# A change to a kernel

A Trainium2 kernel in raw Bass. Each change is traced through the code before it is run; then its result is given, and at the end why.

## The inputs

From the reference program:

~~~python
kernel_name = 'mk_gnn_ffn_d2_gnn_r16_11a3be'
~~~

The reference program's inputs, by name, type and shape:

~~~text
x: float32 [3125, 256]
src: int32 [53125]
dst: int32 [53125]
L0_gnn_Wq: float32 [256, 256]
L0_gnn_bq: float32 [256]
L0_gnn_Wk: float32 [256, 256]
L0_gnn_bk: float32 [256]
L0_gnn_Wv: float32 [256, 256]
L0_gnn_bv: float32 [256]
L0_gnn_Wp: float32 [256, 256]
L0_gnn_bp: float32 [256]
L0_gnn_ln_g: float32 [256]
L0_gnn_ln_b: float32 [256]
L0_gnn_W1: float32 [1024, 256]
L0_gnn_b1: float32 [1024]
L0_gnn_W2: float32 [256, 1024]
L0_gnn_b2: float32 [256]
L0_ffn_Wg: float32 [256, 8]
L0_ffn_bg: float32 [8]
L0_ffn_W1: float32 [8, 256, 1024]
L0_ffn_b1: float32 [8, 1024]
L0_ffn_W2: float32 [8, 1024, 256]
L0_ffn_b2: float32 [8, 256]
L1_gnn_W1: float32 [256, 512]
L1_gnn_a_src1: float32 [4, 128]
L1_gnn_a_dst1: float32 [4, 128]
L1_gnn_b1: float32 [512]
L1_gnn_W2: float32 [512, 512]
L1_gnn_a_src2: float32 [4, 128]
L1_gnn_a_dst2: float32 [4, 128]
L1_gnn_b2: float32 [512]
L1_gnn_W3: float32 [512, 256]
L1_gnn_a_src3: float32 [1, 256]
L1_gnn_a_dst3: float32 [1, 256]
L1_gnn_b3: float32 [256]
L1_gnn_M1: float32 [256, 256]
L1_gnn_mb1: float32 [256]
L1_gnn_M2: float32 [256, 128]
L1_gnn_mb2: float32 [128]
L1_gnn_M3: float32 [128, 256]
L1_gnn_mb3: float32 [256]
L1_ffn_Wr: float32 [256, 8]
L1_ffn_br: float32 [8]
L1_ffn_ln_g: float32 [8, 256]
L1_ffn_ln_b: float32 [8, 256]
L1_ffn_W1: float32 [8, 256, 1024]
L1_ffn_b1: float32 [8, 1024]
L1_ffn_W2: float32 [8, 1024, 256]
L1_ffn_b2: float32 [8, 256]
~~~

## The kernel

This version passes the check below. Parts that the changes do not touch are left out, as marked.

~~~python
from contextlib import ExitStack
import numpy as np
import concourse.bass as bass
from concourse import mybir
F32, BF16, I32, U32 = mybir.dt.float32, mybir.dt.bfloat16, mybir.dt.int32, mybir.dt.uint32
ALU = mybir.AluOpType
ACT = mybir.ActivationFunctionType
AX = mybir.AxisListType
P = 128
N, C, EDGES = 3125, 256, 53125
TILES = -(-N // P)
LAST = N - (TILES - 1) * P
PAIRS = -(-EDGES // (2 * P))
ITEMS = PAIRS + TILES - 1
SUBS = 2 * ITEMS
SUBP = -(-SUBS // P) * P
BLK = SUBP // P
GB = PAIRS // 2
NOWHERE = 4000
BIG = 1.0e30
# ... lines 21 to 27 stand in the diff
    def __init__(self, eng, sem):
        self.eng, self.sem, self.base, self.local, self.per, self.start, self.turns = eng, sem, 0, 0, None, 0, 0
    def loop(self, turns, per):
        self.start, self.per, self.turns = self.base + self.local, per, turns
        return self
    def at(self, t):
        self.base, self.local = self.start + t * self.per, 0
    def over(self):
        self.base, self.local = self.start + self.turns * self.per, 0
    def mark(self, ins):
        self.local += 1
        assert self.per is None or self.local <= self.per or isinstance(self.base, int), "chain"
        ins.then_inc(self.sem, 1)
    def wait(self):
        self.eng.wait_ge(self.sem, self.base + self.local)
    def __call__(self, ins):
        self.mark(ins)
        self.wait()
    def full(self):
        assert self.local == self.per, (self.local, self.per)
def apart(ph, eng):
    eng.sem_inc(ph.passes, 1)
def ready(t, slots=2):
    return t + slots + 1
def free(t):
    return t + 1
def sweep(eng, n, step):
    with eng.Fori(0, n // 2) as i:
        step(2 * i, 0)
# ... lines 57 to 63 stand in the diff
        for j in order:
# ... lines 65 to 70 stand in the diff
        turn(2 * i, 0, n)
        turn(2 * i, 1, n)
    done = (n - depth) // 2 * 2
    for r in range(n - done):
        turn(done, r, n - done)
def ringed(eng, n, ring, steps):
    assert n % ring == 0
    depth = len(steps) - 1
    steps = [s if s else (lambda t, r, i: None) for s in steps]
    def turn(base, i, r, limit):
        for j, step in enumerate(steps):
            d = r + depth - j
            if d >= 0 and d < limit:
                step(base + d, d % ring, i + d // ring)
# ... lines 85 to 91 left out
class Kit:
    def __init__(self, nc, ctx, ins, out):
        self.nc, self.ctx, self.ins, self.out = nc, ctx, ins, out
        sb, dram = self.sb, self.dram
        self.ps = [ctx.enter_context(nc.psum_tensor(f"ps{i}", [P, 512], F32)) for i in range(8)]
        self.ident = sb("ident", [P, P], F32)
        self.ones = sb("ones", [P, P], F32)
        self.before = sb("before", [P, P], F32)
# ... lines 100 to 103 left out
        self.acc = sb("acc", [P, TILES, ACCW], F32)
# ... lines 105 to 108 left out
        self.is_last = sb("is_last", [P, SUBP], F32)
        self.dst_rows = dram("dst_rows", [SUBP, P], BF16)
        self.src_rows = dram("src_rows", [SUBP, P], BF16)
        self.key_rows = dram("key_rows", [SUBP + 1, P], F32)
        self.off_rows = dram("off_rows", [SUBP, P], F32)
# ... lines 114 to 121 stand in the diff
        return self.nc.dram_tensor(name, shape, dt, kind="Internal").ap()
class Phase:
    def __init__(self, k, name):
        self.k, self.name, self.ctx, self.sems = k, name, ExitStack(), []
        self.passes = self.sem("passes")
# ... lines 127 to 132 left out
    def sem(self, name):
        self.sems.append(self.k.nc.alloc_semaphore(name=f"{self.name}_{name}"))
        return self.sems[-1]
    def sb(self, name, shape, dt=F32):
        return self.ctx.enter_context(self.k.nc.sbuf_tensor(f"{self.name}_{name}", shape, dt))
    def block(self):
        return self.ctx.enter_context(self.k.nc.Block())
def wide(row):
    return row.rearrange("(a c) -> a c", a=1).to_broadcast([P, row.shape[0]])
def phase_constants(k, rstd, shift):
    nc = k.nc
    with Phase(k, "const") as ph:
        cleared, base, link = ph.sem("cleared"), ph.sem("base"), ph.sem("link")
# ... lines 146 to 171 left out
        def _(sp):
# ... lines 173 to 177 left out
            sp.dma_start(k.x[0:LAST, TILES - 1, :], k.ins["x"][(TILES - 1) * P:N, :]).then_inc(loaded[-1], 16)
            sp.wait_ge(loaded[-1], 32)
def phase_items(k):
    nc = k.nc
    tail = EDGES - (PAIRS - 1) * 2 * P
    with Phase(k, "items") as ph:
# ... lines 184 to 187 left out
        turn = ph.sb("turn", [P, 1])
# ... lines 189 to 201 left out
        fed, made, link, stored, rows_out = ph.sem("fed"), ph.sem("made"), ph.sem("link"), ph.sem("stored"), ph.sem("rows_out")
# ... lines 203 to 213 left out
        def _(sp):
# ... lines 215 to 222 left out
            for tab, pad in ((k.dst_rows, padb), (k.src_rows, padb), (k.off_rows, padf)):
                sp.dma_start(tab[SUBS:SUBP, :], pad[0:SUBP - SUBS, :]).then_inc(stored, 16)
            sp.dma_start(k.key_rows[SUBS:SUBP + 1, :], padf[0:SUBP + 1 - SUBS, :]).then_inc(stored, 16)
            sp.wait_ge(rows_out, 2)
            for b, (k0, m) in enumerate(kb):
                for tab, tile in ((k.dst_rows, off_b), (k.src_rows, lo_b), (k.off_rows, offs), (k.key_rows, keys)):
                    sp.dma_start(tab[2 * k0:2 * (k0 + m), :].rearrange("(g s) e -> g (s e)", s=2), tile[0:m, b, :]).then_inc(stored, 16)
            sp.wait_ge(stored, 16 * 12)
        @block.tensor
        def _(pe):
            pe.wait_ge(fed, 1)
            for b in range(2):
                mm = nc.tensor.matmul(k.ps[0][0:TILES - 1, 0:1], passed[0:GB, b, :], k.ones[0:GB, 0:1],
                                      start=(b == 0), stop=(b == 1))
            mm.then_inc(made, 1)
            pe.wait_ge(fed, 2)
            nc.tensor.matmul(k.ps[1][:, 0:ITEMS], k.ones[0:TILES - 1, :], stepped[0:TILES - 1, :], start=True, stop=True)
            for b, (k0, m) in enumerate(kb):
                mm = nc.tensor.matmul(k.ps[2 + b][0:m, 0:1], stepped[0:TILES - 1, k0:k0 + m], k.ones[0:TILES - 1, 0:1],
# ... lines 242 to 244 left out
            for a, arr in enumerate((dst, src)):
                for s in range(2):
                    for b in range(2):
                        mm = nc.tensor.matmul(k.ps[4 + 2 * a + s][:, 0:ITEMS], arr[0:GB, b, s * P:(s + 1) * P],
# ... lines 249 to 251 left out
            for a, arr in enumerate((dst, src)):
                for q, (k0, m) in enumerate(kb):
                    for b in range(2):
                        mm = nc.tensor.matmul(k.ps[[0, 1][a]][0:m, q * 256:q * 256 + 256], sel[0:GB, b, k0:k0 + m],
# ... lines 256 to 310 left out
        self.k, self.src, self.eps, self.rstd, self.shift = k, src, eps, rstd, shift
        self.stats, self.mv, self.both = ph.sb("stats", [P, 5, 6]), ph.sb("mv", [P, 5, 2]), ph.sb("both", [P, TILES, 2])
        self.var_ready, self.root_ready = ph.sem("var_ready"), ph.sem("root_ready")
    def tiles(self, v, c, t0):
        for j in range(5):
            c.mark(v.bn_stats(self.stats[:, j:j + 1, :], self.src[:, t0 + j:t0 + j + 1, 0:C]))
        c.wait()
        for j in range(5):
            c.mark(v.bn_aggr(self.both[:, t0 + j, :], self.stats[:, j, :]))
        c.wait()
# ... lines 321 to 333 left out
        link = ph.sem("link")
# ... lines 335 to 356 left out
def phase_dense(k, name, kb, outs, stage, per_stage, evac, per_evac, loads=(), sb=(), stores=(), exps=None, evac_act=None, ahead=None):
    nc = k.nc
    with Phase(k, name) as ph:
        ph.buf = {n: ph.sb(n, shape, dt) for n, shape, dt in sb}
# ... lines 361 to 363 left out
        staged, turned, copied, made, taken, act_taken = (
            ph.sem(s) for s in ("staged", "turned", "copied", "made", "taken", "act_taken"))
        link_s, link_e, stored = ph.sem("link_s"), ph.sem("link_e"), ph.sem("stored")
        ph.capped, ph.exped, ph.summed, ph.divided = (ph.sem(s) for s in ("capped", "exped", "summed", "divided"))
        pst = [k.ps[0], k.ps[1]]
        pso = [[k.ps[2 + s * len(outs) + j] for j in range(len(outs))] for s in range(2)]
# ... lines 370 to 372 left out
        def _(sp):
# ... lines 374 to 382 left out
            if stores:
                sp.wait_ge(stored, 16 * len(stores))
        @block.vector
        def _(dve):
            dve.sem_inc(staged, 2)
            dve.sem_inc(taken, 2)
            cs = Chain(dve, link_s).loop(TILES, per_stage)
            ce = Chain(dve, link_e).loop(TILES, per_evac)
            if loads:
                dve.wait_ge(loaded, 16 * len(loads))
            def stage_step(t, slot):
                dve.wait_ge(turned, free(t))
                cs.at(t)
                stage(ph, t, slot, staged_tile[:, slot, :], cs).then_inc(staged, 1)
                cs.full()
            def evac_step(t, slot):
                dve.wait_ge(made, ready(t))
                ce.at(t)
                evac(ph, t, slot, pso[slot], ce).then_inc(taken, 1)
                ce.full()
            ph.dve = dve
            if ahead:
                first, second = (lambda t, slot, f=f: f(ph, t, slot) for f in ahead)
# ... lines 406 to 409 left out
        def _(act):
            act.sem_inc(copied, 2)
            def copy_step(t, slot):
                act.wait_ge(turned, ready(t))
                act.wait_ge(made, free(t))
                nc.scalar.copy(turned_tile[:, slot, :], pst[slot][:, 0:kb * P]).then_inc(copied, 1)
# ... lines 416 to 418 left out
            def evac_step(t, slot):
                act.wait_ge(made, ready(t))
                evac_act(t, pso[slot]).then_inc(act_taken, 1)
# ... lines 422 to 425 left out
        def _(pe):
            pe.sem_inc(turned, 2)
            pe.sem_inc(made, 2)
            if loads:
                pe.wait_ge(loaded, 16 * len(loads))
            def turn_step(t, slot):
                pe.wait_ge(staged, ready(t))
                pe.wait_ge(copied, free(t))
                for b in range(kb):
                    mm = nc.tensor.transpose(pst[slot][:, b * P:(b + 1) * P], staged_tile[:, slot, b * P:(b + 1) * P],
                                             k.ident[:])
                mm.then_inc(turned, 1)
            def product_step(t, slot):
                pe.wait_ge(copied, ready(t))
                pe.wait_ge(taken, free(t))
                if evac_act:
                    pe.wait_ge(act_taken, free(t))
                for j, (w, width) in enumerate(outs):
                    wt = ph.buf[w] if isinstance(w, str) else w
                    for b in range(kb):
                        mm = nc.tensor.matmul(pso[slot][j][:, 0:width], turned_tile[:, slot, b * P:(b + 1) * P],
                                              wt[:, b, 0:width], start=(b == 0), stop=(b == kb - 1))
                mm.then_inc(made, 1)
# ... lines 449 to 451 left out
def stage_normed(k, src, rstd, shift):
    def stage(ph, t, slot, dst, c):
# ... lines 454 to 456 left out
def row(buf, t, a, b):
    return buf[:, bass.ds(t, 1), a:b].rearrange("p a c -> p (a c)")
# ... lines 459 to 463 left out
def phase_qkv(k, rstd, shift):
# ... lines 465 to 469 left out
    phase_dense(
        k, "qkv", 2, [("wq", C), ("wkv", 2 * C)], stage_normed(k, k.x, rstd, shift), 0, evac, 1,
        sb=[("wq", [P, 2, C], F32), ("wkv", [P, 2, 2 * C], F32), ("bq", [P, C], F32), ("bkv", [P, 2 * C], F32)],
        loads=[("wq", weights(a["L0_gnn_Wq"])), ("wkv", weights(a["L0_gnn_Wkv"])),
               ("bq", wide(a["L0_gnn_bq"])), ("bkv", wide(a["L0_gnn_bkv"]))],
        stores=tile_stores(k.kv_table, k.acc, 2 * C))
def load_batches(sp, used, credits, tables, row_in, between=lambda: None):
# ... lines 477 to 483 left out
        for slot in range(2):
            sp.wait_ge(used, i * 8 + (4 * slot + 4 + credits))
            load(2 * i + (2 + slot), slot)
def phase_attention_edges(k):
    nc = k.nc
    RING = 8
    S = 4
    W = C + HEADS0
    with Phase(k, "edges0") as ph:
        rows = ph.sb("rows", [P, RING, 2, 2 * C])
        index = ph.sb("index", [P, RING, 2], I32)
        dst_row = ph.sb("dst_row", [P, 2, 4 * 256], BF16)
        minus_p, one_col, warm = ph.sb("minus_p", [P, 1]), ph.sb("one_col", [P, 1]), ph.sb("warm", [P, 1])
        hot_t = ph.sb("hot_t", [P, S, 256])
        hot = ph.sb("hot", [P, S, 2 * P])
        prod = ph.sb("prod", [P, 2, 2 * C])
# ... lines 500 to 506 stand in the diff
        row_in = [ph.sem(f"row_in{s}") for s in range(2)]
        hot_t_made, q_made, multiplied, reduced, clipped, exped, hot_made, weighted, summed, added = (
            ph.sem(s) for s in ("hot_t_made", "q_made", "multiplied", "reduced", "clipped", "exped", "hot_made",
                                "weighted", "summed", "added"))
        link_a, link_h = ph.sem("link_a"), ph.sem("link_h")
        psq, pso = k.ps[0:S], k.ps[S:2 * S]
        block = ph.block()
        @block.sync
        def _(sp):
            def clear_routed():
                sp.wait_ge(consts, 3)
                for j in range(ZERO_DMAS):
                    sp.dma_start(k.routed_in[j * P * per:(j + 1) * P * per, :].rearrange("(p r) c -> p (r c)", p=P),
                                 zero[:]).then_inc(zero_in, 16)
            load_batches(sp, hot_t_made, S, [(k.dst_rows, dst_row)], row_in, clear_routed)
            sp.wait_ge(zero_in, 16 * ZERO_DMAS)
        @block.gpsimd
        def _(pool):
            def gather(t, r, i):
# ... lines 526 to 531 left out
                if isinstance(t, int) and t == 1:
                    nc.gpsimd.memset(k.acc[:, :, 0:W], 0.0).then_inc(cleared, 1)
# ... lines 534 to 539 left out
        def _(act):
# ... lines 541 to 543 left out
            def one_hot_t(t, r, i):
                act.wait_ge(row_in[r // 4], (i + 1) * 16)
                act.wait_ge(q_made, free(t))
                act.activation(hot_t[:, r % S, :], dst_row[:, r // 4, r % 4 * 256:(r % 4 + 1) * 256], ACT.Abs,
                               bias=minus_p[:, 0:1]).then_inc(link_a, 1)
# ... lines 549 to 551 left out
            def exps(t, r, i):
                act.wait_ge(clipped, ready(t, S))
                act.wait_ge(summed, free(t))
                act.activation(out_rows[:, r % S, :, C:W], score[:, r % S, :].rearrange("p (s h) -> p s h", s=2),
                               ACT.Exp).then_inc(exped, 1)
            def one_hot(t, r, i):
                for s in range(2):
                    last = act.activation(hot[:, r % S, s * P:(s + 1) * P], k.iota_row[:, 0:P], ACT.Abs,
                                          bias=k.dst_in[:, bass.ds(2 * t + s, 1)], scale=-1.0)
                last.then_inc(link_h, 1)
# ... lines 562 to 571 left out
        def _(pe):
            pe.sem_inc(q_made, S)
            pe.sem_inc(summed, S)
            def q_of_edges(t, r, i):
                n = pe.value_load(k.item_tile[0:1, bass.ds(t, 1)], min_val=0, max_val=TILES - 1)
                pe.wait_ge(hot_t_made, ready(t, S))
                pe.wait_ge(multiplied, free(t))
                for s in range(2):
                    mm = nc.tensor.matmul(psq[r % S][:, s * C:(s + 1) * C], hot_t[:, r % S, s * P:(s + 1) * P],
                                          row(k.h, n, 0, C), start=True, stop=True)
                mm.then_inc(q_made, 1)
            def sums(t, r, i):
                pe.wait_ge(weighted, ready(t, S))
                pe.wait_ge(exped, ready(t, S))
                pe.wait_ge(hot_made, ready(t, S))
                pe.wait_ge(added, free(t))
                for s in range(2):
                    mm = nc.tensor.matmul(pso[r % S][:, 0:W], hot[:, r % S, s * P:(s + 1) * P], out_rows[:, r % S, s, :],
                                          start=(s == 0), stop=(s == 1))
                mm.then_inc(summed, 1)
            ringed(pe, ITEMS, RING, [q_of_edges, None, None, None, None, sums])
        @block.vector
        def _(dve):
# ... lines 595 to 597 left out
            v.tensor_scalar(minus_p[:], k.iota_p[:], -1.0, None, ALU.mult).then_inc(consts, 1)
            for s in (multiplied, reduced, clipped, weighted, added):
                dve.sem_inc(s, S)
            def stage_index(t, r):
                v.tensor_copy(index[:, r, :], k.src_of[:, bass.ds(2 * t, 2)]).then_inc(indexed, 1)
            def multiply(t, r, i):
                dve.wait_ge(gathered[r], (i + 1) * 32)
                dve.wait_ge(q_made, ready(t, S))
                dve.wait_ge(reduced, t + S - 1)
                v.tensor_tensor(prod[:, r % 2, :], psq[r % S][:, 0:2 * C], rows[:, r, :, 0:C], ALU.mult).then_inc(multiplied, 1)
            def reduce(t, r, i):
                dve.wait_ge(multiplied, ready(t, S))
                dve.wait_ge(exped, free(t))
                v.tensor_reduce(score[:, r % S, :], prod[:, r % 2, :].rearrange("p (g d) -> p g d", d=HD0), AX.X, ALU.add
                                ).then_inc(reduced, 1)
            def clip(t, r, i):
                dve.wait_ge(reduced, ready(t, S))
                v.tensor_scalar(score[:, r % S, :], score[:, r % S, :], 10.0, -10.0, ALU.min, ALU.max).then_inc(clipped, 1)
            def weigh(t, r, i):
                dve.wait_ge(summed, free(t))
                dve.wait_ge(exped, ready(t, S))
# ... lines 619 to 622 left out
            def add(t, r, i):
                n = dve.value_load(k.item_tile[0:1, bass.ds(t, 1)], min_val=0, max_val=TILES - 1)
                dve.wait_ge(weighted, ready(t, S))
                stage_index(t + RING, r)
                dve.wait_ge(summed, ready(t, S))
# ... lines 628 to 636 left out
def phase_attention_out(k, rstd, shift):
    nc, a = k.nc, k.ins
    def stage(ph, t, slot, dst, c):
# ... lines 640 to 642 left out
        return v.tensor_tensor(dst.rearrange("p (h d) -> p h d", d=HD0),
                               row(k.acc, t, 0, C).rearrange("p (h d) -> p h d", d=HD0),
                               den[:, slot, :].rearrange("p (h o) -> p h o", o=1).to_broadcast([P, HEADS0, HD0]), ALU.mult)
    def evac(ph, t, slot, ps, c):
        v, feat = nc.vector, ph.buf["feat"]
        c(v.tensor_scalar(feat[:, slot, :], row(k.x, t, 0, C), rstd[:, bass.ds(t, 1)], shift[:, bass.ds(t, 1)],
                          ALU.mult, ALU.add))
        c(v.tensor_tensor(feat[:, slot, :], feat[:, slot, :], ph.buf["bp"][:], ALU.add))
        return v.tensor_tensor(row(k.h, t, 0, C), ps[0][:, 0:C], feat[:, slot, :], ALU.add)
    phase_dense(k, "proj", 2, [("wp", C)], stage, 2, evac, 2,
                sb=[("wp", [P, 2, C], F32), ("bp", [P, C], F32), ("den", [P, 2, HEADS0], F32), ("feat", [P, 2, C], F32)],
                loads=[("wp", weights(a["L0_gnn_Wp"])), ("bp", wide(a["L0_gnn_bp"]))])
# ... lines 655 to 743 stand in the diff
                sp.dma_start(dst, src).then_inc(f.weights_in, 16)
            sp.wait_ge(f.weights_in, 16 * len(loads))
# ... lines 746 to 775 stand in the diff
            return ctx.enter_context(k.nc.sbuf_tensor(f"{name}_{n}", shape, dt))
        self.logits = sb("logits", [P, TILES, EXPERTS], F32)
        self.share = sb("share", [P, TILES, 2], F32)
        self.place = sb("place", [P, TILES, 2], I32)
        self.expert = sb("expert", [P, 64], I32)
def phase_gate(k, name, r, wg, bg, rstd, shift):
    nc = k.nc
    def stage(ph, t, slot, dst, c):
        for d in (row(k.h, t, 0, C), dst):
            last = nc.vector.tensor_scalar(d, row(k.x, t, 0, C), rstd[:, bass.ds(t, 1)], shift[:, bass.ds(t, 1)],
                                           ALU.mult, ALU.add)
        return last
    def evac(ph, t, slot, ps, c):
        return nc.vector.tensor_tensor(row(r.logits, t, 0, EXPERTS), ps[0][:, 0:EXPERTS], ph.buf["bg"][:], ALU.add)
    phase_dense(k, name, 2, [("wg", EXPERTS)], stage, 0, evac, 0,
                sb=[("wg", [P, 2, EXPERTS], F32), ("bg", [P, EXPERTS], F32)],
                loads=[("wg", weights(wg)), ("bg", wide(bg))])
def phase_route(k, name, r):
    nc = k.nc
    TE = TILES * EXPERTS
    with Phase(k, name) as ph:
# ... lines 797 to 799 left out
        which = ph.sb("which", [P, TILES, 2])
        both, incl, pos, tmp = (ph.sb(n, [P, TILES, EXPERTS]) for n in ("both", "incl", "pos", "tmp"))
# ... lines 802 to 804 left out
        count, tiles_f, ends = (ph.sb(n, [P, EXPERTS]) for n in ("count", "tiles_f", "ends"))
        count_i = ph.sb("count_i", [P, EXPERTS], I32)
        placef = ph.sb("placef", [P, TILES, 2])
        of_tile = ph.sb("of_tile", [P, 2, 64])
        link, diff, exped, masked, counted, placed = (ph.sem(s) for s in ("link", "diff", "exped", "masked", "counted", "placed"))
# ... lines 810 to 822 left out
        def _(dve):
# ... lines 824 to 839 left out
            c(v.tensor_tensor(both[:], both[:], real[:].rearrange("p (t a) -> p t a", a=1).to_broadcast([P, TILES, EXPERTS]), ALU.mult))
# ... lines 841 to 845 left out
            v.tensor_tensor(r.share[:, :, 1], r1[:], e2[:], ALU.mult)
            dve.wait_ge(counted, 1)
            total = k.ps[1][:, 0:TE].rearrange("p (t e) -> p t e", e=EXPERTS)
            inner = k.ps[0][:, 0:TE].rearrange("p (t e) -> p t e", e=EXPERTS)
            dve.wait_ge(zeroed, 1)
            for e in range(EXPERTS):
                c.mark(v.tensor_tensor_scan(incl[:, :, e], total[:, :, e], zero[:, 0:TILES], 0.0, ALU.add, ALU.add))
# ... lines 853 to 865 stand in the diff
                c(v.tensor_reduce(placef[:, :, j], tmp[:], AX.X, ALU.add))
            c(v.tensor_copy(r.place[:], placef[:]))
            dve.sem_inc(placed, 1)
            c(v.tensor_scalar(of_tile[:, 0, :], k.iota_row[:, 0:64], ends[:, 0:1], None, ALU.is_ge))
            for e in range(1, EXPERTS - 1):
                c(v.scalar_tensor_tensor(of_tile[:, e % 2, :], k.iota_row[:, 0:64], ends[:, e:e + 1], of_tile[:, (e - 1) % 2, :],
                                         ALU.is_ge, ALU.add))
            v.tensor_copy(r.expert[:], of_tile[:, (EXPERTS - 2) % 2, :])
        @block.gpsimd
        def _(pool):
            pool.wait_ge(placed, 1)
            for t in range(TILES):
                m = P if t < TILES - 1 else LAST
                for j in range(2):
                    nc.gpsimd.indirect_dma_start(k.routed_in, bass.IndirectOffsetOnAxis(ap=r.place[0:m, t, j:j + 1], axis=0),
                                                 k.h[0:m, t, 0:C], None).then_inc(scattered, 16)
            pool.wait_ge(scattered, 16 * 2 * TILES)
# ... lines 883 to 944 stand in the diff
def phase_combine(k, name, r, rstd, shift, last):
    nc = k.nc
    RING = 8
    with Phase(k, name) as ph:
        got = ph.sb("got", [P, RING, C])
        gathered = [ph.sem(f"gathered{i}") for i in range(RING)]
        added, link, stored = ph.sem("added"), ph.sem("link"), ph.sem("stored")
        m = None if last else Moments(k, ph, k.x, 1e-5, rstd, shift)
        block = ph.block()
        steps = [(t, j) for t in range(TILES) for j in range(2)]
# ... lines 955 to 964 left out
        def _(dve):
            v, c = nc.vector, Chain(dve, link)
            for i, (t, j) in enumerate(steps):
# ... lines 968 to 971 left out
                v.scalar_tensor_tensor(k.x[0:m_, t, :], got[0:m_, i % RING, :], r.share[0:m_, t, j:j + 1], k.x[0:m_, t, :],
                                       ALU.mult, ALU.add).then_inc(added, 1)
# ... lines 974 to 983 left out
        def _(sp):
            if last:
                for g in range(TILES // 5):
                    n = 5 if g < TILES // 5 - 1 else 4
                    sp.wait_ge(added, 2 * (5 * g + n))
                    sp.dma_start(k.out[5 * g * P:(5 * g + n) * P, :].rearrange("(t p) c -> p t c", p=P),
                                 k.x[:, 5 * g:5 * g + n, :]).then_inc(stored, 16)
                sp.wait_ge(added, 2 * TILES)
                sp.dma_start(k.out[(TILES - 1) * P:N, :], k.x[0:LAST, TILES - 1, :]).then_inc(stored, 16)
                sp.wait_ge(stored, 16 * (TILES // 5 + 1))
# ... lines 994 to 1002 left out
        def sb(n, shape):
            return ctx.enter_context(k.nc.sbuf_tensor(f"span_{n}", shape, BF16))
# ... lines 1005 to 1007 left out
        self.tail = sb("tail", [P, BLK, P])
        self.in_item = sb("in_item", [P, BLK, P])
        self.carry = sb("carry", [4, SUBP + 1])
        self.down = sb("down", [4, SUBP])
        self.up = sb("up", [4, SUBP])
def phase_spans(k, s, layers):
    nc = k.nc
    flat, at, parts = k.h[:].rearrange("p t c -> p (t c)"), 0, []
    def take(*shape):
# ... lines 1017 to 1023 left out
    with Phase(k, "spans") as ph:
        key, off = ph.sb("key", [P, BLK, P]), ph.sb("off", [P, BLK, P])
        first_next = ph.sb("first_next", [P, BLK])
        first, last_ = ph.sb("first", [4, SUBP + 1]), ph.sb("last", [4, SUBP + 1])
        same, low = ph.sb("same", [P, BLK, P]), ph.sb("low", [P, BLK, P])
        loaded, link, flagged, turned = ph.sem("loaded"), ph.sem("link"), ph.sem("flagged"), ph.sem("turned")
# ... lines 1030 to 1032 left out
        def _(sp):
# ... lines 1034 to 1041 left out
            for w, vecs, _, wt, av in parts:
                sp.dma_start(wt, weights(w)).then_inc(w_loaded, 16)
                for i, vec in enumerate(vecs):
                    sp.dma_start(av[:, i, :], wide(vec.rearrange("h d -> (h d)"))).then_inc(w_loaded, 16)
# ... lines 1046 to 1048 left out
        def _(dve):
# ... lines 1050 to 1083 left out
            for w, (vec, _), wa, wt, av in parts:
                heads, width = vec.shape
# ... lines 1086 to 1104 left out
        self.rows = buf["shared"][:, 0:ring * 2 * self.W].rearrange("p (r s w) -> p r s w", s=2, w=self.W)
# ... lines 1106 to 1113 left out
def phase_gat_dense(k, g, kb, w, wa, ahead, stage, sb, loads):
    nc = k.nc
    H, D = g.H, g.D
# ... lines 1117 to 1129 left out
def phase_gat_scores(k, g):
    nc, H = k.nc, g.H
    RING = 8
    HT = H * TILES
    with Phase(k, f"gat{g.n}_scores") as ph:
        rows = ph.sb("rows", [P, 2, 2, 4 * 256], BF16)
# ... lines 1136 to 1142 left out
        hots, chosen, made, masked, picks, dst_taken, cut, link = (
            ph.sem(s) for s in ("hots", "chosen", "made", "masked", "picks", "dst_taken", "cut", "link"))
# ... lines 1145 to 1231 left out
        turned, masked, scanned, ends_in, carried, cins, passed, back_out, taken, shifted, exped, link = (
            ph.sem(n) for n in ("turned", "masked", "scanned", "ends_in", "carried", "cins", "passed", "back_out", "taken",
                                "shifted", "exped", "link"))
# ... lines 1235 to 1316 left out
def phase_gat_edges(k, g):
    nc, H, D = k.nc, g.H, g.D
    S = 4
    RING = 2 * S if H == 1 else S
# ... lines 1321 to 1323 left out
    B = g.W - A + H + 1
    with Phase(k, f"gat{g.n}_edges") as ph:
        rows = [g.rows[:, r] for r in range(RING)]
# ... lines 1327 to 1346 left out
            def scale(t, r, i):
                slot = r % S
                act.wait_ge(bare, ready(t, S))
                act.wait_ge(summed, free(t))
                for s in range(2):
                    for h in range(H - by_act, H):
                        last = act.mul(hot[:, slot, s, h, :], hot[:, slot, s, H, :],
                                       g.of_src[:, h, bass.ds(2 * t + s, 1)])
                last.then_inc(scaled, 1)
# ... lines 1356 to 1416 left out
        link, shifted, exped = ph.sem("link"), ph.sem("shifted"), ph.sem("exped")
# ... lines 1418 to 1444 left out
        v, part = nc.vector, ph.buf["part"]
# ... lines 1446 to 1461 left out
            last = v.scalar_tensor_tensor(ph.buf["part"][:, slot, h * D:(h + 1) * D], row(k.h, t, a, b), g.own[:, h, bass.ds(t, 1)],
                                          row(k.acc, t, a, b), ALU.mult, ALU.add)
        last.then_inc(ph.summed, 1)
    def divide(ph, t, slot):
        part = ph.buf["part"][:, slot, :]
# ... lines 1467 to 1478 left out
        return v.tensor_tensor(dst, ph.buf["part"][:, slot, :], ph.buf["neg"][:, slot, :], ALU.add)
# ... lines 1480 to 1508 left out
    heads, width = a["L1_gnn_a_src1"].shape
# ... lines 1510 to 1518 left out
        ahead, stage, sb, loads, kb = None, stage_normed(k, k.x, rstd, shift), [], [], C // P
# ... lines 1520 to 1531 left out
    rstd, shift = k.sb("rstd", [P, TILES], F32), k.sb("shift", [P, TILES], F32)
# ... lines 1533 to 1571 left out
~~~

## The check

Each version is built for the chip and then run in the instruction-level simulator with its race detector on. The run must end, and the outputs must be finite and agree with the reference within bounds. A version can fail by a data race, a semaphore race, a deadlock, NaN or inf, wrong values, a read of memory that it has not written, or a refusal by the build. The simulator fills memory that was never written with NaN and refuses most reads of bytes that still belong to an earlier tile. The race detector takes semaphore waits and drains, with what follows from them, as order. Queue order serves between TensorE's matmuls and transposes, except in the row-tile case below; on another engine it does not order a compute instruction's write after an earlier compute instruction's read, whatever the distance. It also counts as data races, when nothing orders them, two engines on one PSUM bank and 32-partition quadrant, reads included; two matmuls from different row tiles of one tiling mode into one bank and quadrant; and two Pool instructions in which different Q7 cores both read or both write the same 16 partitions, the cores being counted from each operand's start partition. A wait on an engine's compute instruction covers its earlier compute instructions. Most reads of SBUF or PSUM bytes last written under another tensor's name are refused, padding included.

## Change 1, to the kernel above

~~~diff
--- before.py
+++ after.py
@@ -21,7 +21,8 @@
 HEADS0, HD0 = 8, 32
 HID = 1024
 EXPERTS = 8
-SLOTS_X = (2 * N + EXPERTS * (P - 1)) // P
+GROUP = 2 * P
+SLOTS_X = (2 * N + EXPERTS * (GROUP - 1)) // GROUP
 TABW = 516
 ACCW = 524
 class Chain:
@@ -57,7 +58,7 @@
         step(2 * i + 1, 1)
     if n % 2:
         step(n - 1, 0)
-def staggered(eng, n, steps, order=None):
+def staggered(eng, n, steps, order=None, unrolled=False):
     depth = len(steps) - 1
     order = [j for j in order or range(len(steps)) if steps[j]]
     def turn(base, r, limit):
@@ -65,6 +66,10 @@
             d = r + depth - j
             if 0 <= d < limit:
                 steps[j](base + d, d % 2)
+    if unrolled:
+        for r in range(-depth, n):
+            turn(0, r, n)
+        return
     for r in range(-depth, 0):
         turn(0, r, n)
     with eng.Fori(0, (n - depth) // 2) as i:
@@ -114,8 +119,8 @@
         self.kv_table = dram("kv_table", [TILES * P, 512], F32)
         self.h_table = dram("h_table", [TILES * P, TABW], F32)
         self.h_table3 = dram("h_table3", [TILES * P, 257], F32)
-        self.routed_in = dram("routed_in", [SLOTS_X * P, C], F32)
-        self.routed_out = dram("routed_out", [SLOTS_X * P, C], F32)
+        self.routed_in = dram("routed_in", [SLOTS_X * GROUP, C], F32)
+        self.routed_out = dram("routed_out", [SLOTS_X * GROUP, C], F32)
     def sb(self, name, shape, dt):
         return self.ctx.enter_context(self.nc.sbuf_tensor(name, shape, dt))
     def dram(self, name, shape, dt):
@@ -500,7 +505,7 @@
         score = ph.sb("score", [P, S, 2 * HEADS0])
         out_rows = ph.sb("out_rows", [P, S, 2, W])
         per = 2
-        ZERO_DMAS = SLOTS_X // per
+        ZERO_DMAS = SLOTS_X * GROUP // (P * per)
         zero, zero_in = ph.sb("zero", [P, per * C]), ph.sem("zero_in")
         cleared, consts, indexed = ph.sem("cleared"), ph.sem("consts"), ph.sem("indexed")
         gathered = [ph.sem(f"gathered{r}") for r in range(RING)]
@@ -655,89 +660,105 @@
 class Ffn:
     def __init__(self, ph, sets):
         self.w1, self.w2 = ph.sb("w1", [P, sets, 2, HID]), ph.sb("w2", [P, sets, HID // P, C])
-        self.b1, self.b2 = ph.sb("b1", [P, sets, HID // P]), ph.sb("b2", [P, sets, C])
-        self.g, self.b = ph.sb("g", [P, sets, 2]), ph.sb("b", [P, sets, 2])
-        self.rows, self.turned = ph.sb("rows", [P, 2, C]), ph.sb("turned", [P, 2, 2, P])
-        self.hidden = ph.sb("hidden", [P, 2, HID // P, P])
+        self.b1 = ph.sb("b1", [P, EXPERTS, HID // P])
+        self.rows, self.turned = ph.sb("rows", [P, 2, 2, C]), ph.sb("turned", [P, 2, 2, GROUP])
+        self.hidden = ph.k.acc[:].rearrange("p t w -> p (t w)")[:, 0:2 * HID // P * GROUP].rearrange("p (s j n) -> p s j n", s=2, j=HID // P)
         self.rows_ready, self.turns, self.copies = ph.sem("rows_ready"), ph.sem("turns"), ph.sem("copies")
         self.ups, self.gelus, self.downs, self.taken = (ph.sem(s) for s in ("ups", "gelus", "downs", "taken"))
         self.rows_in, self.up_in, self.down_in = ([ph.sem(f"{n}{s}") for s in range(2)] for n in ("rows_in", "up_in", "down_in"))
         self.warm = ph.sb("warm", [P, 1])
-        self.weights_in = ph.sem("weights_in")
-def ffn_tensor(k, f, pe, n, wait_rows, wait_up, wait_down, multi):
+        self.weights_in, self.biases_turned = ph.sem("weights_in"), ph.sem("biases_turned")
+BANKS = HID // P // 2
+def ffn_tensor(k, f, pe, n, wait_rows, wait_up, wait_down, multi, tail=GROUP):
     nc = k.nc
-    pst, psh = [k.ps[0], k.ps[1]], [[k.ps[2], k.ps[3]], [k.ps[4], k.ps[5]]]
-    pso = [k.ps[6], k.ps[7]]
-    for s in (f.turns, f.ups, f.downs):
-        pe.sem_inc(s, 2)
+    pst, psh, pso = [k.ps[0], k.ps[1]], k.ps[2:2 + BANKS], [k.ps[6], k.ps[7]]
+    pe.sem_inc(f.turns, 2)
+    pe.sem_inc(f.downs, 2)
+    def width(t):
+        return tail if isinstance(t, int) and t == n - 1 else GROUP
     def turn(t, slot):
         wait_rows(pe, t, slot)
         pe.wait_ge(f.copies, free(t))
-        for b in range(2):
-            mm = nc.tensor.transpose(pst[slot][:, b * P:(b + 1) * P], f.rows[:, slot, b:C:2], k.ident[:])
+        for s in range(width(t) // P):
+            for b in range(2):
+                mm = nc.tensor.transpose(pst[slot][:, b * GROUP + s * P:b * GROUP + (s + 1) * P],
+                                         f.rows[:, slot, s, b:C:2], k.ident[:])
         mm.then_inc(f.turns, 1)
     def up(t, slot):
+        m = width(t)
         wait_up(pe, t, slot)
         pe.wait_ge(f.copies, ready(t))
-        pe.wait_ge(f.gelus, free(t))
         w = slot if multi else 0
-        for j in range(HID // P):
-            for b in range(2):
-                mm = nc.tensor.matmul(psh[slot][j // 4][:, (j % 4) * P:(j % 4 + 1) * P], f.w1[:, w, b, j:HID:HID // P],
-                                      f.turned[:, slot, b, :], start=(b == 0), stop=(b == 1))
-        mm.then_inc(f.ups, 1)
+        for q in range(BANKS):
+            pe.wait_ge(f.gelus, t * BANKS + q + 1)
+            for j in (2 * q, 2 * q + 1):
+                for b in range(2):
+                    mm = nc.tensor.matmul(psh[q][:, j % 2 * GROUP:j % 2 * GROUP + m], f.w1[:, w, b, j * P:(j + 1) * P],
+                                          f.turned[:, slot, b, 0:m], start=(b == 0), stop=(b == 1))
+            mm.then_inc(f.ups, 1)
     def down(t, slot):
         wait_down(pe, t, slot)
-        pe.wait_ge(f.gelus, ready(t))
+        pe.wait_ge(f.gelus, (t + 2) * BANKS)
         pe.wait_ge(f.taken, free(t))
         w = slot if multi else 0
-        for j in range(HID // P):
-            mm = nc.tensor.matmul(pso[slot][:, 0:C], f.hidden[:, slot, j, :], f.w2[:, w, j, :],
-                                  start=(j == 0), stop=(j == HID // P - 1))
+        for s in range(width(t) // P):
+            for j in range(HID // P):
+                mm = nc.tensor.matmul(pso[slot][:, s * C:(s + 1) * C], f.hidden[:, slot, j, s * P:(s + 1) * P],
+                                      f.w2[:, w, j, :], start=(j == 0), stop=(j == HID // P - 1))
         mm.then_inc(f.downs, 1)
-    staggered(pe, n, [turn, up, down])
-def turned_copy(k, f, dve, wait_up, multi, affine):
+    staggered(pe, n, [turn, up, down], unrolled=not multi)
+def turned_copy(k, f, dve, n, of, tail=GROUP):
     v = k.nc.vector
     dve.sem_inc(f.copies, 2)
     def copy(t, slot):
-        w = slot if multi else 0
-        wait_up(dve, t, slot)
+        m = tail if isinstance(t, int) and t == n - 1 else GROUP
         dve.wait_ge(f.turns, ready(t))
-        dve.wait_ge(f.ups, free(t))
+        dve.wait_ge(f.ups, t * BANKS)
         ps = k.ps[slot]
-        if affine:
+        if of:
+            scale, offset = of(t)
             for b in range(2):
-                last = v.tensor_scalar(f.turned[:, slot, b, :], ps[:, b * P:(b + 1) * P], f.g[:, w, b:b + 1],
-                                       f.b[:, w, b:b + 1], ALU.mult, ALU.add)
+                last = v.tensor_scalar(f.turned[:, slot, b, 0:m], ps[:, b * GROUP:b * GROUP + m], scale(b), offset(b),
+                                       ALU.mult, ALU.add)
         else:
-            last = v.tensor_copy(f.turned[:, slot, :, :], ps[:, 0:2 * P].rearrange("p (b n) -> p b n", b=2))
+            last = v.tensor_copy(f.turned[:, slot, :, 0:m], ps[:, 0:2 * GROUP].rearrange("p (b n) -> p b n", b=2)[:, :, 0:m])
         last.then_inc(f.copies, 1)
     return copy
-def ffn_scalar(k, f, act, n, wait_up, multi):
-    act.sem_inc(f.gelus, 2)
+def ffn_scalar(k, f, act, n, expert, tail=GROUP, unrolled=False):
+    act.sem_inc(f.gelus, BANKS)
+    act.sem_inc(f.ups, BANKS)
     def gelu(t, slot):
-        w = slot if multi else 0
-        wait_up(act, t, slot)
-        act.wait_ge(f.ups, ready(t))
+        m = tail if isinstance(t, int) and t == n - 1 else GROUP
+        e = expert(t)
         act.wait_ge(f.downs, free(t))
-        for j in range(HID // P):
-            last = act.activation(f.hidden[:, slot, j, :], k.ps[2 + 2 * slot + j // 4][:, (j % 4) * P:(j % 4 + 1) * P],
-                                  ACT.Gelu, bias=f.b1[:, w, j:j + 1])
-        last.then_inc(f.gelus, 1)
+        for q in range(BANKS):
+            act.wait_ge(f.ups, (t + 1) * BANKS + q + 1)
+            for j in (2 * q, 2 * q + 1):
+                last = act.activation(f.hidden[:, slot, j, 0:m], k.ps[2 + q][:, j % 2 * GROUP:j % 2 * GROUP + m],
+                                      ACT.Gelu, bias=e(j))
+            last.then_inc(f.gelus, 1)
     act.activation(f.warm[:], k.ones[:, 0:1], ACT.Gelu)
-    sweep(act, n, gelu)
+    if unrolled:
+        for t in range(n):
+            gelu(t, t % 2)
+    else:
+        sweep(act, n, gelu)
 def phase_node_ffn(k, rstd, shift):
     nc, a = k.nc, k.ins
+    groups, tail = -(-TILES // 2), P if TILES % 2 else GROUP
     with Phase(k, "ffn0") as ph:
         f = Ffn(ph, 1)
-        part = ph.sb("part", [P, 2, C])
+        part = ph.sb("part", [P, 2, 2, C])
+        ln_g, ln_b, b2 = ph.sb("g", [P, 2]), ph.sb("b", [P, 2]), ph.sb("b2", [P, C])
+        b1_rows = ph.sb("b1_rows", [HID // P, P])
         link = ph.sem("link")
         block = ph.block()
-        loads = [(f.w1[:, 0], a["L0_gnn_W1"].rearrange("(p b) n -> p b n", b=2)),
-                 (f.w2[:, 0], a["L0_gnn_W2"].rearrange("(p j) n -> p j n", p=P)),
-                 (f.b1[:, 0, :], a["L0_gnn_b1"].rearrange("(p j) -> p j", p=P)), (f.b2[:, 0, :], wide(a["L0_gnn_b2"])),
-                 (f.g[:, 0, :], a["L0_gnn_ln_g"].rearrange("(p b) -> p b", b=2)),
-                 (f.b[:, 0, :], a["L0_gnn_ln_b"].rearrange("(p b) -> p b", b=2))]
+        loads = [(b1_rows[:], a["L0_gnn_b1"].rearrange("(j q) -> j q", q=P)),
+                 (f.w1[:, 0], a["L0_gnn_W1"].rearrange("(p b) n -> p b n", b=2)),
+                 (f.w2[:, 0], a["L0_gnn_W2"].rearrange("(j q) n -> q j n", q=P)),
+                 (b2[:], wide(a["L0_gnn_b2"])),
+                 (ln_g[:], a["L0_gnn_ln_g"].rearrange("(p b) -> p b", b=2)),
+                 (ln_b[:], a["L0_gnn_ln_b"].rearrange("(p b) -> p b", b=2))]
         @block.sync
         def _(sp):
             for dst, src in loads:
@@ -746,30 +767,43 @@
         @block.tensor
         def _(pe):
             pe.wait_ge(f.weights_in, 16 * len(loads))
-            ffn_tensor(k, f, pe, TILES, lambda e, t, s: e.wait_ge(f.rows_ready, ready(t)),
-                       lambda e, t, s: None, lambda e, t, s: None, False)
+            nc.tensor.transpose(k.ps[7][:, 0:HID // P], b1_rows[:], k.ident[0:HID // P, 0:HID // P]).then_inc(f.biases_turned, 1)
+            pe.wait_ge(f.biases_turned, 2)
+            ffn_tensor(k, f, pe, groups, lambda e, t, s: e.wait_ge(f.rows_ready, ready(t)),
+                       lambda e, t, s: None, lambda e, t, s: None, False, tail)
         @block.scalar
         def _(act):
-            act.wait_ge(f.weights_in, 16 * len(loads))
-            ffn_scalar(k, f, act, TILES, lambda e, t, s: None, False)
+            act.wait_ge(f.biases_turned, 1)
+            act.copy(f.b1[:, 0, :], k.ps[7][:, 0:HID // P]).then_inc(f.biases_turned, 1)
+            act.wait_ge(f.biases_turned, 2)
+            ffn_scalar(k, f, act, groups, lambda t: lambda j: f.b1[:, 0, j:j + 1], tail, True)
         @block.vector
         def _(dve):
             v = nc.vector
             dve.sem_inc(f.rows_ready, 2)
             dve.sem_inc(f.taken, 2)
             dve.wait_ge(f.weights_in, 16 * len(loads))
-            c = Chain(dve, link).loop(TILES, 2)
+            c = Chain(dve, link).loop(groups, 2)
+            def tiles(t):
+                return tail // P if isinstance(t, int) and t == groups - 1 else 2
             def stage(t, slot):
                 dve.wait_ge(f.turns, free(t))
-                v.tensor_scalar(f.rows[:, slot, :], row(k.h, t, 0, C), rstd[:, bass.ds(t, 1)], shift[:, bass.ds(t, 1)],
-                                ALU.mult, ALU.add).then_inc(f.rows_ready, 1)
+                for s in range(tiles(t)):
+                    last = v.tensor_scalar(f.rows[:, slot, s, :], row(k.h, 2 * t + s, 0, C), rstd[:, bass.ds(2 * t + s, 1)],
+                                           shift[:, bass.ds(2 * t + s, 1)], ALU.mult, ALU.add)
+                last.then_inc(f.rows_ready, 1)
             def take(t, slot):
+                n = tiles(t)
                 c.at(t)
-                c(v.tensor_tensor(part[:, slot, :], row(k.h, t, 0, C), f.b2[:, 0, :], ALU.add))
+                c(v.tensor_tensor(part[:, slot, 0:n, :], k.h[:, bass.ds(2 * t, n), 0:C],
+                                  b2[:].rearrange("p (a c) -> p a c", a=1).to_broadcast([P, n, C]), ALU.add))
                 dve.wait_ge(f.downs, ready(t))
-                c(v.tensor_tensor(part[:, slot, :], part[:, slot, :], k.ps[6 + slot][:, 0:C], ALU.add))
-                v.tensor_tensor(row(k.x, t, 0, C), row(k.x, t, 0, C), part[:, slot, :], ALU.add).then_inc(f.taken, 1)
-            staggered(dve, TILES, [stage, turned_copy(k, f, dve, lambda e, t, s: None, False, True), None, take])
+                c(v.tensor_tensor(part[:, slot, 0:n, :], part[:, slot, 0:n, :],
+                                  k.ps[6 + slot][:, 0:n * C].rearrange("p (a c) -> p a c", c=C), ALU.add))
+                v.tensor_tensor(k.x[:, bass.ds(2 * t, n), :], k.x[:, bass.ds(2 * t, n), :], part[:, slot, 0:n, :], ALU.add
+                                ).then_inc(f.taken, 1)
+            of = lambda t: (lambda b: ln_g[:, b:b + 1], lambda b: ln_b[:, b:b + 1])
+            staggered(dve, groups, [stage, turned_copy(k, f, dve, groups, of, tail), None, take], unrolled=True)
 class Route:
     def __init__(self, k, ctx, name):
         def sb(n, shape, dt):
@@ -853,13 +887,13 @@
             c.wait()
             c(v.tensor_tensor(pos[:], incl[:], total, ALU.subtract))
             c(v.tensor_tensor(pos[:], pos[:], inner, ALU.add))
-            c(v.tensor_scalar(count[:], incl[:, TILES - 1, :], float(P - 1), None, ALU.add))
+            c(v.tensor_scalar(count[:], incl[:, TILES - 1, :], float(GROUP - 1), None, ALU.add))
             c(v.tensor_copy(count_i[:], count[:]))
-            c(v.tensor_scalar(count_i[:], count_i[:], 7, None, ALU.arith_shift_right))
+            c(v.tensor_scalar(count_i[:], count_i[:], 8, None, ALU.arith_shift_right))
             c(v.tensor_copy(tiles_f[:], count_i[:]))
             c(v.tensor_tensor_scan(ends[:], tiles_f[:], zero[:, 0:EXPERTS], 0.0, ALU.add, ALU.add))
             c(v.tensor_tensor(count[:], ends[:], tiles_f[:], ALU.subtract))
-            c(v.tensor_scalar(count[:], count[:], float(P), None, ALU.mult))
+            c(v.tensor_scalar(count[:], count[:], float(GROUP), None, ALU.mult))
             c(v.tensor_tensor(pos[:], pos[:], count[:].rearrange("p (a e) -> p a e", a=1).to_broadcast([P, TILES, EXPERTS]), ALU.add))
             for j in range(2):
                 c(v.tensor_tensor(tmp[:], pos[:], hot[:, j], ALU.mult))
@@ -883,62 +917,82 @@
 def phase_experts(k, name, r, prefix, norm):
     nc, a = k.nc, k.ins
     w = {n: a[f"{prefix}_{n}"] for n in ("W1", "b1", "W2", "b2")}
-    if norm:
-        w |= {n: a[f"{prefix}_{n}"] for n in ("ln_g", "ln_b")}
     with Phase(k, name) as ph:
         f = Ffn(ph, 2)
-        result = ph.sb("result", [P, 2, C])
+        result = ph.sb("result", [P, 2, 2, C])
+        b1_rows = ph.sb("b1_rows", [EXPERTS * HID // P, P])
+        b2 = ph.sb("b2", [P, EXPERTS, C])
+        scale, offset = ph.sb("scale", [P, EXPERTS, 2]), ph.sb("offset", [P, EXPERTS, 2])
         stored, drained = ph.sem("stored"), ph.sem("drained")
         block = ph.block()
-        up_dmas = 4 if norm else 2
+        smalls = 4 if norm else 2
         def rows_there(e, t, slot):
             e.wait_ge(f.rows_in[slot], (t // 2 + 1) * 16)
         def up_there(e, t, slot):
-            e.wait_ge(f.up_in[slot], (t // 2 + 1) * (16 * up_dmas))
+            e.wait_ge(f.up_in[slot], (t // 2 + 1) * 16)
         def down_there(e, t, slot):
-            e.wait_ge(f.down_in[slot], (t // 2 + 1) * 32)
+            e.wait_ge(f.down_in[slot], (t // 2 + 1) * 16)
+        def expert(eng, t):
+            return eng.value_load(r.expert[0:1, bass.ds(t, 1)], min_val=0, max_val=EXPERTS - 1)
         @block.sync
         def _(sp):
-            def expert(t):
-                return sp.value_load(r.expert[0:1, bass.ds(t, 1)], min_val=0, max_val=EXPERTS - 1)
+            sp.dma_start(b1_rows[:], w["b1"].rearrange("e (j q) -> (e j) q", q=P)).then_inc(f.weights_in, 16)
             def load_rows(t, slot):
                 sp.wait_ge(f.turns, free(t))
-                sp.dma_start(f.rows[:, slot, :], k.routed_in[bass.ds(t * P, P), :]).then_inc(f.rows_in[slot], 16)
+                sp.dma_start(f.rows[:, slot], k.routed_in[bass.ds(t * GROUP, GROUP), :].rearrange("(s p) c -> p s c", p=P)
+                             ).then_inc(f.rows_in[slot], 16)
+                if isinstance(t, int) and t == 0:
+                    sp.dma_start(b2[:], w["b2"].rearrange("(a e) c -> a e c", a=1).to_broadcast([P, EXPERTS, C])).then_inc(f.weights_in, 16)
+                    if norm:
+                        for tile, n_ in ((scale, "ln_g"), (offset, "ln_b")):
+                            sp.dma_start(tile[:], a[f"{prefix}_{n_}"].rearrange("e (p b) -> p e b", b=2)).then_inc(f.weights_in, 16)
             def load_up(t, slot):
-                n, s = expert(t), f.up_in[slot]
-                sp.wait_ge(f.gelus, free(t))
-                sp.dma_start(f.w1[:, slot], w["W1"][bass.ds(n, 1)].rearrange("a (p b) n -> p (a b) n", b=2)).then_inc(s, 16)
-                sp.dma_start(f.b1[:, slot, :], w["b1"][bass.ds(n, 1)].rearrange("a (p j) -> p (a j)", p=P)).then_inc(s, 16)
-                if norm:
-                    for tile, n_ in ((f.g, "ln_g"), (f.b, "ln_b")):
-                        sp.dma_start(tile[:, slot, :], w[n_][bass.ds(n, 1)].rearrange("a (p b) -> p (a b)", b=2)).then_inc(s, 16)
+                n = expert(sp, t)
+                sp.wait_ge(f.ups, t * BANKS)
+                sp.dma_start(f.w1[:, slot], w["W1"][bass.ds(n, 1)].rearrange("a (p b) n -> p (a b) n", b=2)).then_inc(f.up_in[slot], 16)
             def load_down(t, slot):
-                n, s = expert(t), f.down_in[slot]
-                sp.wait_ge(f.taken, free(t))
-                sp.dma_start(f.w2[:, slot], w["W2"][bass.ds(n, 1)].rearrange("a (p j) n -> p (a j) n", p=P)).then_inc(s, 16)
-                sp.dma_start(f.b2[:, slot, :], w["b2"][bass.ds(n, 1)].to_broadcast([P, C])).then_inc(s, 16)
+                n = expert(sp, t)
+                sp.wait_ge(f.downs, free(t))
+                sp.dma_start(f.w2[:, slot], w["W2"][bass.ds(n, 1)].rearrange("a (j q) n -> q (a j) n", q=P)).then_inc(f.down_in[slot], 16)
             staggered(sp, SLOTS_X, [load_rows, load_up, load_down])
         @block.tensor
         def _(pe):
+            pe.wait_ge(f.weights_in, 16 * smalls)
+            nc.tensor.transpose(k.ps[7][:, 0:EXPERTS * HID // P], b1_rows[:], k.ident[0:EXPERTS * HID // P, 0:EXPERTS * HID // P]
+                                ).then_inc(f.biases_turned, 1)
+            pe.wait_ge(f.biases_turned, 2)
             ffn_tensor(k, f, pe, SLOTS_X, rows_there, up_there, down_there, True)
         @block.scalar
         def _(act):
-            ffn_scalar(k, f, act, SLOTS_X, up_there, True)
+            act.wait_ge(f.biases_turned, 1)
+            act.copy(f.b1[:].rearrange("p e j -> p (e j)"), k.ps[7][:, 0:EXPERTS * HID // P]).then_inc(f.biases_turned, 1)
+            act.wait_ge(f.biases_turned, 2)
+            def bias(t):
+                n = expert(act, t)
+                return lambda j: f.b1[:, bass.ds(n, 1), j:j + 1].rearrange("p e j -> p (e j)")
+            ffn_scalar(k, f, act, SLOTS_X, bias)
         @block.vector
         def _(dve):
             dve.sem_inc(f.taken, 2)
+            dve.wait_ge(f.weights_in, 16 * smalls)
+            def affine(t):
+                n = expert(dve, t)
+                return (lambda b: scale[:, bass.ds(n, 1), b:b + 1].rearrange("p e b -> p (e b)"),
+                        lambda b: offset[:, bass.ds(n, 1), b:b + 1].rearrange("p e b -> p (e b)"))
             def take(t, slot):
-                down_there(dve, t, slot)
+                n = expert(dve, t)
                 dve.wait_ge(f.downs, ready(t))
                 dve.wait_ge(drained, free(t))
-                nc.vector.tensor_tensor(result[:, slot, :], k.ps[6 + slot][:, 0:C], f.b2[:, slot, :], ALU.add).then_inc(f.taken, 1)
-            staggered(dve, SLOTS_X, [turned_copy(k, f, dve, up_there, True, norm), None, take])
+                nc.vector.tensor_tensor(result[:, slot], k.ps[6 + slot][:, 0:2 * C].rearrange("p (s c) -> p s c", c=C),
+                                        b2[:, bass.ds(n, 1), :].to_broadcast([P, 2, C]), ALU.add).then_inc(f.taken, 1)
+            staggered(dve, SLOTS_X, [turned_copy(k, f, dve, SLOTS_X, affine if norm else None), None, take])
         @block.gpsimd
         def _(pool):
             pool.sem_inc(drained, 2)
             def store(t, slot):
                 pool.wait_ge(f.taken, ready(t))
-                pool.dma_start(k.routed_out[bass.ds(t * P, P), :], result[:, slot, :]).then_inc(stored, 16)
+                pool.dma_start(k.routed_out[bass.ds(t * GROUP, GROUP), :].rearrange("(s p) c -> p s c", p=P), result[:, slot]
+                               ).then_inc(stored, 16)
                 pool.wait_ge(stored, (t + 1) * 16)
                 pool.sem_inc(drained, 1)
             sweep(pool, SLOTS_X, store)
~~~

### Trace

**Step 1. Hunks in order.**
- Constants: `GROUP = 256`; `SLOTS_X = (6250 + 8*255)//256 = 8290//256 = 32` (it was 56).
- `staggered`: gains an `unrolled` path.
- `Kit`: `routed_in` and `routed_out` become 8192 rows.
- edges0: `ZERO_DMAS = 32*256//256 = 32`.
- `Ffn`: `hidden` becomes a view of `k.acc`; `b1` holds all experts; `rows` and `turned` double; `biases_turned` is new; `g`, `b`, `b2` leave.
- `ffn_tensor`: hidden banks ps2..ps5 are single buffered, with per-bank counts on `ups` and `gelus`.
- `turned_copy`, `ffn_scalar`: new waits; the start credit of `ups` moves from TensorE to ScalarE.
- `phase_node_ffn`: 13 groups, tail 128, biases transposed through ps7.
- `phase_route`: rounding by 255, shift 8, factor 256.
- `phase_experts`: small tables loaded once on `weights_in`; expert values loaded on four engines.

**Step 2. Shapes and routing.** Is every padded row covered? Each of the 32 clears covers `P*per = 256` rows, which makes 8192. Starts are multiples of 256, and the tiles total at most 32. The `expert` table has 64 entries and the highest index is 31. The sum over e = 0..6 gives at most 7, inside `max_val=EXPERTS - 1`. The numbers agree.

**Step 3. `hidden` over `acc`.** `2 * HID // P * GROUP` is 16*256 = 4096 floats, and acc has 25*524 = 13100. Gelu writes `hidden[:, slot, j, 0:m]` before `down` reads the same columns, under the name acc. Proj read acc earlier, in its own phase. How later phases refill acc stands in omitted lines.

**Step 4. Weight order.** `b1_rows` row j, column q holds b1[128j+q], so the transpose puts it at partition q, column j. W1 columns `j*P:(j+1)*P` give the same hidden index, and W2 is read as `(j q) n -> q j n`. The W1 row order `(p b)` matches `rows[..., b:C:2]`. The values agree.

**Step 5. PSUM in ffn0.** `turn` fills 512 fp32 of ps0 or ps1, one bank. `up(t)` waits for `gelus >= 4t+q+1`; with credit 4 that is `gelu(t-1, q)`, the last reader of bank 2+q. `down(t)` waits for 4(t+2), all four of `gelu(t)`. For t = 0 these are 1..4 and 8; for t = 6, 25..28 and 32; for t = 12, 49..52 and 56. Within a bank the second column group's start clears only bits of a finished group, which the Trainium skill describes as not changing data. The ps7 bias transpose is read by ScalarE, and TensorE waits for `biases_turned` 2 before going on. No unordered pair of engines on one bank appears.

**Step 6. Unrolled loop in ffn0.** TensorE has depth 2: r = -2 runs turn 0; r = -1 runs turn 1, up 0; r = 0 runs turn 2, up 1, down 0; r = 12 runs down 12. VectorE at r runs stage r+3, copy r+2, take r. `copy(r+2)` needs turn r+2 and `ups >= 4(r+2)`, which is up r. `up(r+1)` needs copy r+1 and gelu r, and gelu r needs down r-2. No cycle here. In the tail, t = 12 uses m = 128 and tile 24 only. `part[slot]` is reused two groups later; the chain wait in take t-1 covers the last read of take t-2.

**Step 7. The credit on `ups`.** Can different increments meet one wait? `act.sem_inc(f.ups, BANKS)` is on ScalarE, while `mm.then_inc(f.ups, 1)` is on TensorE. VectorE's `copy(1)` waits for 4. `up(0)` needs gelus 1..4, supplied by `act.sem_inc(f.gelus, BANKS)`, which precedes the `ups` credit. TensorE could therefore add 4 before ScalarE's credit lands, so that wait can be met either way. The data are safe regardless, because t = 1 has no earlier reader of slot 1. At 8 and above, `up(1)` needs `gelus >= 5`, which follows the credit. This leaves a possible semaphore race at a single wait, in ffn0, though normal timing puts ScalarE's credit well before.

**Step 8. Start of `phase_experts`.** Who supplies the first `turns`? The sync engine issues `b1_rows` (`weights_in` reaches 16), then enters `staggered`. At r = -2 it calls `load_rows(0, 0)`, whose first line is `sp.wait_ge(f.turns, free(t))`, that is turns >= 1. The b2 load follows that wait, under `if isinstance(t, int) and t == 0:`, and so do `ln_g` and `ln_b`.

TensorE starts with `pe.wait_ge(f.weights_in, 16 * smalls)`, which is 32 without norm and 64 with it. The credit `pe.sem_inc(f.turns, 2)` sits inside `ffn_tensor`, called only after that wait, the bias transpose and `pe.wait_ge(f.biases_turned, 2)`.

Counting: `weights_in` stands at 16, TensorE wants at least 32, and the missing 16 come from a DMA that the sync engine issues only after turns >= 1. `turns` stands at 0, and its only increments are `pe.sem_inc(f.turns, 2)` and `mm.then_inc(f.turns, 1)` in `turn`, both behind TensorE's wait. Neither can move.

**Step 9. Can anything break that cycle?** VectorE waits for the same `weights_in` total before anything else that matters. ScalarE waits for `biases_turned` 1, which comes from TensorE's transpose. The GpSimd engine adds only to `drained` and then waits for `taken`. No other printed line increments `weights_in` or `turns`, and both semaphores are made by `Ffn` for this phase. In ffn0 all loads are issued unconditionally, so the cycle belongs to experts alone.

**Step 10. Remaining expert waits, briefly.** `load_up(t)` waits for `ups >= 4t`, meaning `up(t-2)` with the credit; `load_down` waits for `down(t-2)`. `b2[:, bass.ds(n, 1), :].to_broadcast([P, 2, C])` is a legal one-to-two broadcast. `up_in` and `down_in` now count 16 per load, matching one DMA each. None of it is reached.

**Step 11. Weighing.** Two faults remain. The `ups` credit is a possible semaphore race at a single wait, earlier in the run and without effect on data. The wait cycle between the sync engine and TensorE at the head of `phase_experts` holds on every schedule. The forecast is a deadlock in the first experts phase, with a semaphore race report as the lesser alternative.

Verdict before the run: it deadlocks (chance of passing: 3 in 100).

### Result

The version failed with a semaphore race.

~~~text
SemaphoreRace: PE (I-2765) increments semaphore 104:ffn0_ups from 7 to 8 and is not ordered after DVE (I-3506)'s wait for it >= 4, which can be met by Activation (I-3314) (incremented it to 4) and also by this update: on hardware the wait may pass after either.
~~~

## Trying a fix

Step 7: Activation's credit to 4 and PE's increments of `ffn0_ups` up to 8 can both meet DVE's wait for 4. Crediting `ups` before `gelus` orders PE's increments after the counted credit. Step 8's deadlock is mended too, by issuing the small loads before `staggered`.

~~~diff
--- before.py
+++ after.py
@@ -726,6 +726,6 @@
     return copy
 def ffn_scalar(k, f, act, n, expert, tail=GROUP, unrolled=False):
+    act.sem_inc(f.ups, BANKS)
     act.sem_inc(f.gelus, BANKS)
-    act.sem_inc(f.ups, BANKS)
     def gelu(t, slot):
         m = tail if isinstance(t, int) and t == n - 1 else GROUP
@@ -938,13 +938,12 @@
         def _(sp):
             sp.dma_start(b1_rows[:], w["b1"].rearrange("e (j q) -> (e j) q", q=P)).then_inc(f.weights_in, 16)
+            sp.dma_start(b2[:], w["b2"].rearrange("(a e) c -> a e c", a=1).to_broadcast([P, EXPERTS, C])).then_inc(f.weights_in, 16)
+            if norm:
+                for tile, n_ in ((scale, "ln_g"), (offset, "ln_b")):
+                    sp.dma_start(tile[:], a[f"{prefix}_{n_}"].rearrange("e (p b) -> p e b", b=2)).then_inc(f.weights_in, 16)
             def load_rows(t, slot):
                 sp.wait_ge(f.turns, free(t))
                 sp.dma_start(f.rows[:, slot], k.routed_in[bass.ds(t * GROUP, GROUP), :].rearrange("(s p) c -> p s c", p=P)
                              ).then_inc(f.rows_in[slot], 16)
-                if isinstance(t, int) and t == 0:
-                    sp.dma_start(b2[:], w["b2"].rearrange("(a e) c -> a e c", a=1).to_broadcast([P, EXPERTS, C])).then_inc(f.weights_in, 16)
-                    if norm:
-                        for tile, n_ in ((scale, "ln_g"), (offset, "ln_b")):
-                            sp.dma_start(tile[:], a[f"{prefix}_{n_}"].rearrange("e (p b) -> p e b", b=2)).then_inc(f.weights_in, 16)
             def load_up(t, slot):
                 n = expert(sp, t)
~~~

`up(0)` adds to `ups` only after its wait on `gelus`, whose credit now follows the credit on `ups`, so the wait for 4 is safe; the same holds for `load_up(1)` in the experts. With all small loads issued first, `weights_in` reaches 32 or 64 without `turns`, and TensorE then gives that credit. No total or buffer size changes. The remaining risk lies in expert waits never yet reached and in reuse of `acc` by left-out lines. Chance of passing: 82 in 100.

The patched version passed the check.

The pass confirms that the patched version has neither the race nor any other fault that the check finds; it was not run on a chip. The patch cures both faults: the swap mends the `ups` credit in both phases, and the moved loads open the experts' wait cycle. Neither hunk was run alone, so the deadlock itself is not proven by a run. Given up is the issue of the first row load ahead of the b2, `ln_g` and `ln_b` loads.

## Why change 1 failed

The rule is the check's: an increment that a wait did not count, but that can help to meet it in place of those that it did count, must be ordered after that wait, or after the increments that it did count. Before the change TensorE gave the credit itself, in `for s in (f.turns, f.ups, f.downs):`, so its own order supplied this.

Only the checker objects, by the code: `copy(1)` first writes slot 1 of `turned`, which has no earlier reader, and `gelu(0)` follows ScalarE's own credit.

The trace in hindsight. Step 7 found the very wait and both increments, and its numbers recount correctly. Step 11 went wrong: it ranked this as "a possible semaphore race at a single wait" below the deadlock, leaning on step 7's "normal timing puts ScalarE's credit well before" and on the data being safe. Neither matters to the check, which goes by order and needs no unlucky schedule. Step 11 itself called the race "earlier in the run", which should have decided it.

Step 7's "at a single wait, in ffn0" is also too narrow: in `phase_experts`, `sp.wait_ge(f.ups, t * BANKS)` in `load_up(1)` and the wait of `copy(1)` stand against the same two sources (the failing run did not reach them). Step 1's "expert values loaded on four engines" is a miscount: `expert` is called on three, the sync engine, ScalarE and VectorE; nothing in the forecast rests on it.

The wait cycle of steps 8 and 9 recounts as real: 16 of `weights_in` against 32 or 64, with the `turns` credit behind that wait. The failing run stopped before it, and the patched version, which issues the small loads first, no longer has it.

To carry over. When a start credit moves to another engine than the one that counts the semaphore up, check for each waited value whether the counting engine can reach it without the credit, by increments ordered neither after the wait nor after that credit. If so, and the waiting engine is not itself ordered after that credit or after enough increments to meet the value, the check reports a race even where no data can be harmed, and it does so before any fault in a later phase.
